# A change to a kernel

A Trainium2 kernel in raw Bass. Each change is traced through the code before it is run; then its result is given, and at the end why.

## The inputs

From the reference program:

~~~python
kernel_name = 'mk_gnn_preln_d2_gnn_r16_6123b6'
~~~

The reference program's inputs, by name, type and shape:

~~~text
x: float32 [3125, 256]
src: int32 [100000]
dst: int32 [100000]
edge_weight: float32 [100000]
L0_gnn_W1: float32 [256, 256]
L0_gnn_b1: float32 [256]
L0_gnn_g1: float32 [256]
L0_gnn_be1: float32 [256]
L0_gnn_W2: float32 [256, 256]
L0_gnn_b2: float32 [256]
L0_gnn_g2: float32 [256]
L0_gnn_be2: float32 [256]
L0_gnn_Wp: float32 [256, 256]
L0_gnn_bp: float32 [256]
L1_gnn_W1: float32 [256, 512]
L1_gnn_attn_l1: float32 [8, 64]
L1_gnn_attn_r1: float32 [8, 64]
L1_gnn_W2: float32 [512, 256]
L1_gnn_attn_l2: float32 [1, 256]
L1_gnn_attn_r2: float32 [1, 256]
~~~

## The kernel

This version passes the check below. Parts that the changes do not touch are left out, as marked.

~~~python
from contextlib import ExitStack
import concourse.bass as bass
from concourse import mybir
F32 = mybir.dt.float32
I32 = mybir.dt.int32
BF16 = mybir.dt.bfloat16
F8 = mybir.dt.float8e4
ALU = mybir.AluOpType
ACT = mybir.ActivationFunctionType
AX = mybir.AxisListType.X
P = 128
N = 3125
NB = 25
NP = NB * P
# ... lines 15 to 25 left out
GW = 20 * P
D = 256
BIG = 1.0e30
EPS = 1e-5
# ... lines 30 to 36 stand in the diff
SB = 16
NSL = 13
SL0 = 8
SW = NSL * P
RB = 3
NPAIR = 392
NHEX = 49
HX = NB * 64
# ... lines 45 to 57 left out
    def inc(self, name=None):
        self.n += 1
        if name is not None:
            self.at[name] = self.n
        return self.sem, 1
    def last(self):
        return self.sem, self.n
# ... lines 65 to 127 left out
for name_ in (["bcast chunks", "bcast chunks 2", "bcast windows", "regs"] + [("slot table", n_) for n_ in range(12)] + ["pas", "counts"]
# ... lines 129 to 131 left out
def program(nc, x, src, dst, ew, w1, b1, g1, be1, w2, b2, g2, be2, wp, bp,
            gw1, al1, ar1, gw2, al2, ar2, out):
    ctx = ExitStack()
    with ctx:
        def sb(name, shape, dt=F32):
            return ctx.enter_context(nc.sbuf_tensor(name, shape, dt))
        def sem(name):
# ... lines 139 to 145 stand in the diff
        tab_d = dram("tab_d", [N1, 3 * P], I32)
        edp_d = dram("edp_d", [EP + 2], I32)
        trlo_d = dram("trlo_d", [16 * NG, P], BF16)
        trhi_d = dram("trhi_d", [16 * NG, P], BF16)
# ... lines 150 to 160 stand in the diff
        mid = sb("mid", [P, 2 * J + 2048])
        negh, negt = mid[:, 0:J], mid[:, J:2 * J]
        ndl = mid[:, 2 * J:2 * J + 1024].rearrange("p (u n) -> p u n", u=2)
        srci = mid[:, 2 * J + 1024:].bitcast(I32).rearrange("p (u n) -> p u n", u=2)
# ... lines 165 to 177 left out
        ones = sb("ones", [P, P])
# ... lines 179 to 183 left out
        pidx = sb("pidx", [P, 1])
        kidx = sb("kidx", [P, 1])
        small = sb("small", [P, 512])
# ... lines 187 to 194 stand in the diff
        rstd = sb("rstd", [P, NB])
        nmr = sb("nmr", [P, NB])
        nmu = sb("nmu", [P, NB])
# ... lines 198 to 200 left out
        den = sb("den", [P, NB, 8])
# ... lines 202 to 212 left out
        ps = ctx.enter_context(nc.psum_tensor("ps", [P, 8 * 512], F32))
        def bank(i):
            return ps[:, 512 * i:512 * (i + 1)]
        pbig = [ps[:, 1024 * i:1024 * (i + 1)] for i in range(3)]
        tp = [bank(4), bank(5)]
        mp = [bank(6), bank(7)]
# ... lines 219 to 221 left out
        def col(ap, w):
            return bc(ap.rearrange("p (k o) -> p k o", o=1), [P, ap.shape[1], w])
        def every(ap, n):
            return bc(ap.rearrange("p (o d) -> p o d", o=1), [P, n, ap.shape[1]])
        a1f = a1[:, :, :].rearrange("p b n -> p (b n)")
        exps_ps = bank(7)[:, 0:128].rearrange("p (q w) -> p q w", q=8)
# ... lines 228 to 233 stand in the diff
        zrow = a3[0:1, 4000:4512]
        last = a3[0:1, 5500:5500 + 3 * P].bitcast(I32)
        junk = a3[:, 4600:4600 + N1]
        srows = a0[:, 0:3 * SW].bitcast(I32).rearrange("p (k w) -> p k w", k=NSL)
        srowf = a0[:, 0:3 * SW].rearrange("p (k w) -> p k w", k=NSL)
        s_int = a0[:, 3 * SW:4 * SW].bitcast(I32)
        s_far = a0[:, 3 * SW:4 * SW]
        s_lo = a0[:, 4 * SW:5 * SW]
        s_hi = a0[:, 5 * SW:6 * SW].bitcast(I32)
        s_code = a0[:, 6 * SW:7 * SW]
        t_lo, t_code = (a4[:, S // 2 * i:S // 2 * (i + 1)].bitcast(BF16) for i in range(2))
# ... lines 245 to 248 left out
        iox = oh[:, :, :, :].rearrange("p a b c -> p (a b c)")[:, 0:P * SG // 2].bitcast(BF16).rearrange("p (d s) -> p d s", s=SG)
        ohr = a0[:, 0:RB * SB * P // 2].bitcast(BF16).rearrange("p (r g d s) -> p r g d s", r=RB, g=SB // SG, s=SG)
        mvr = a0[:, RB * SB * P // 2:RB * SB * (P + 4 * WC) // 2].bitcast(BF16).rearrange("p (r g k d s) -> p r g k d s", r=RB, k=4, g=SB // SG, s=SG)
        stage = a3[:, 0:4 * HX].rearrange("p (u k n) -> p u k n", u=2, k=2)
        piece = [a0[:, PC * u:PC * (u + 1)] for u in range(NPC)]
        asmall = a0[:, PC * NPC:PC * NPC + HX]
        a6 = a0[:, PC * NPC + HX:13000]
# ... lines 256 to 271 left out
        trb = [a4[:, o:o + 448].bitcast(BF16).rearrange("p (g e) -> p g e", e=P) for o in (0, 448)]
        rows2f = a6[:, 0:3072]
        rows2 = rows2f.bitcast(I32).rearrange("p (k u w) -> p k u w", k=4, u=2)
        rf2 = a4[:, 896:1920].rearrange("p (k w) -> p k w", k=4)
        ytw, ytf = a6[:, 0:256], a6[:, 256:512]
# ... lines 277 to 288 stand in the diff
        msmall = a4[:, 0:HX]
        coef = [wts[:, 512 * i:512 * (i + 1)] for i in range(R2)]
        rows_d = [a1f[:, 3200 * i:3200 * (i + 1)] for i in range(2)]
        el2 = a1f[:, 0:J].rearrange("p (j h) -> p j h", h=1)
# ... lines 293 to 304 left out
        elv = a0[:, 0:JH * 8]
        ers = [a0[:, 6400:6400 + JH * 8], a1f[:, JH * 8:2 * JH * 8]]
        fvs = a1f[:, 0:JH * 8]
        ctm = a4[0:8, 0:4 * (P + 1)].rearrange("p (k n) -> p k n", k=4)
        def ysl(slot, K=2):
            return yt[:, :, :].rearrange("p u n -> p (u n)")[:, P * K * slot:P * K * (slot + 1)]
# ... lines 311 to 322 left out
        mx_out, msmall_in, src2_in = (sem(n) for n in ("mx_out", "msmall_in", "src2_in"))
# ... lines 324 to 340 left out
        act_gelu, act_norm, act_keep, act_exp = (sem(n) for n in ("act_gelu", "act_norm", "act_keep", "act_exp"))
        pe_look, pe_carry = sem("pe_look"), sem("pe_carry")
        head_oh, head_mm, head_add, head_mul, head_ex = (sem(n) for n in ("head_oh", "head_mm", "head_add", "head_mul", "head_ex"))
        act_elu, act_heads2 = sem("act_elu"), sem("act_heads2")
        pool_clear, pool_own = sem("pool_clear"), sem("pool_own")
        act_own = sem("act_own")
        V = Steps(sem("vector_step"))
# ... lines 348 to 362 left out
        def vector(e):
            regs = [e.alloc_register(f"vb{i}") for i in range(4)]
            def plan(sh, n, top, o, ci, name):
# ... lines 366 to 379 left out
                e.tensor_scalar(nbs, bs, -128.0, None, ALU.mult).then_inc(*V.inc())
                e.tensor_tensor(cs, sio[:, 0:n], bs, ALU.subtract).then_inc(*V.inc())
# ... lines 382 to 385 left out
            def fold(g, at, k, i, n, c, H):
                e.wait_ge(*V.last())
                e.tensor_tensor(ftmp[:, 0:n], g[:, k, 0:n], at[:, i, :], ALU.mult).then_inc(*V.inc())
# ... lines 389 to 414 left out
            for k in range(0, NSL, 2):
                e.tensor_scalar(junk, pbig[0][:, 0:N1], sio[:, k:k + 1], None, ALU.is_le, ALU.add, accum_out=cs[:, k:k + 1]).then_inc(*V.inc())
                e.wait_ge(*V.last())
                e.tensor_copy(smalli[:, k:k + 1], cs[:, k:k + 1]).then_inc(*V.inc(("slot chunks", k)))
                e.wait_ge(*V.last())
            e.wait_ge(pe_prep, PREP["bcast windows"])
            for k in range(4):
                e.wait_ge(*V.last())
                e.tensor_scalar(junk, pbig[1][:, 0:N1], wio[:, k:k + 1], None, ALU.is_lt, ALU.add, accum_out=cw[:, k:k + 1]).then_inc(*V.inc())
            e.wait_ge(*V.last())
            e.wait_ge(act_chunks, 2 * (NSL // 2))
            e.tensor_tensor(vs, sio[:, :], cs, ALU.subtract).then_inc(*V.inc())
            e.tensor_tensor(cw, cw, wio[:, :], ALU.add).then_inc(*V.inc())
            e.wait_ge(*V.last())
            e.tensor_scalar(m4v, vs, -float(WIN), None, ALU.mult).then_inc(*V.inc())
# ... lines 430 to 440 left out
            e.scalar_tensor_tensor(out=vs, in0=vs, scalar=float(W2), in1=bkf, op0=ALU.mult, op1=ALU.add).then_inc(*V.inc("slot numbers"))
# ... lines 442 to 495 left out
            def job(name):
# ... lines 497 to 519 left out
                elif kind == "histogram":
# ... lines 521 to 527 left out
                    e.tensor_tensor(ohh[:, u, 0:jn, :], every(iotab[:, 0:NB], jn), col(hib[:, j0:j0 + jn], NB), ALU.is_equal).then_inc(*V.inc(("histogram", g)))
# ... lines 529 to 534 left out
                elif kind == "kidx":
                    e.tensor_scalar(small[:, 480:483], ioc[:, 1:4], 25.0, None, ALU.mult).then_inc(*V.inc())
# ... lines 537 to 541 left out
                    e.scalar_tensor_tensor(out=kidx[:, :], in0=small[:, 488:489], scalar=-25.0, in1=pidx[:, :],
                                           op0=ALU.mult, op1=ALU.add).then_inc(*V.inc("kidx"))
# ... lines 544 to 554 left out
                elif kind == "neg":
# ... lines 556 to 559 left out
                    elif name[1] == 1:
                        e.wait_ge(*V.last())
                        e.tensor_scalar(negh[:, :], negh[:, :], BIG, -BIG, ALU.mult, ALU.add).then_inc(*V.inc())
                        e.tensor_scalar(negt[:, :], negt[:, :], BIG, -BIG, ALU.mult, ALU.add).then_inc(*V.inc())
# ... lines 564 to 575 left out
                elif kind == "count":
                    if name[1] == 0:
                        e.wait_ge(*V.last())
                        e.memset(cnt, 0.0).then_inc(*V.inc())
                        e.tensor_scalar(small[:, 32:32 + NB], ioc[:, 0:NB], float(P), -0.5, ALU.mult, ALU.add).then_inc(*V.inc("thresholds"))
# ... lines 581 to 583 left out
                elif kind == "counts":
                    e.wait_ge(counts_act, NB - SPLIT)
                    e.wait_ge(*V.last())
                    e.tensor_scalar(small[:, SPLIT:NB], small[:, 64 + SPLIT:64 + NB], float(J), 0.5, ALU.add, ALU.mult).then_inc(*V.inc("counts"))
# ... lines 588 to 591 left out
                elif kind == "turned":
                    w, part = name[1:]
                    o = (slo, shi)[w]
                    if part == 0:
# ... lines 596 to 603 left out
                        e.tensor_copy(o, sti).then_inc(*V.inc(("parts", w)))
# ... lines 605 to 622 left out
                elif kind == "ndl":
                    e.wait_ge(pe_prep, PREP[name])
                    e.tensor_scalar(ndl[:, name[1], :], mp[1][:, :], -1.0, None, ALU.mult).then_inc(*V.inc(name))
# ... lines 626 to 629 left out
            def conv(number, name, o):
# ... lines 631 to 633 left out
                if name == "stats":
# ... lines 635 to 637 left out
                    e.tensor_tensor(h, bank(5)[:, 0:D], vec[:, ib, :], ALU.add).then_inc(*V.inc(("product free", number, o)))
                    e.wait_ge(*V.last())
                    stats(b, h, ("mv", number, o))
                elif name == "gelu":
                    e.wait_ge(scaled, SCALED[number, "stats", o])
                    e.scalar_tensor_tensor(out=h, in0=h, scalar=nmu[:, b:b + 1], in1=vec[:, ib + 1, :], op0=ALU.add, op1=ALU.mult).then_inc(*V.inc())
                    e.wait_ge(*V.last())
                    e.scalar_tensor_tensor(out=h, in0=h, scalar=rstd[:, b:b + 1], in1=vec[:, ib + 2, :],
                                           op0=ALU.mult, op1=ALU.add).then_inc(*V.inc(("h", number, o)))
                elif name == "residual":
                    e.wait_ge(pe_project, o + 1)
                    e.tensor_tensor(xres[:, b, :], xres[:, b, :], bank(6)[:, 0:D], ALU.add).then_inc(*V.inc(("x", o)))
                    e.wait_ge(*V.last())
                    stats(b, xres[:, b, :], ("mv", 3, o))
                elif name == "keep":
                    e.wait_ge(pe_features, o + 1)
                    eb = bank(0)[:, 0:16] if o >= TAILED else bank(6)[:, D:D + 16]
# ... lines 655 to 664 left out
            for t in range(max(CONV1) + 1):
# ... lines 666 to 668 left out
                if t == 4:
                    e.wait_ge(small_in, 16)
                    d = asmall[:, SMALL * (NB - 1):SMALL * NB]
                    e.tensor_tensor(d, d, ident[:, 0:SMALL], ALU.add).then_inc(*V.inc("own rows of the last"))
# ... lines 673 to 676 left out
            e.wait_ge(hist_mm, NG)
            e.tensor_copy(deg[:, :], mp[0][:, 0:NB]).then_inc(*V.inc("deg"))
            e.wait_ge(tr_out, 64)
# ... lines 680 to 686 stand in the diff
                e.wait_ge(*V.last())
                e.tensor_tensor_scan(small[:, 32:32 + NB], ones[:, 0:NB], small[:, 0:NB], 0.0, ALU.mult, ALU.add).then_inc(*V.inc())
                e.wait_ge(*V.last())
                e.tensor_tensor(small[:, 64:64 + NB], small[:, 32:32 + NB], small[:, 0:NB], ALU.subtract).then_inc(*V.inc())
                e.wait_ge(*V.last())
                e.tensor_tensor(small[:, 64:64 + NB], small[:, 64:64 + NB], mp[0][:, 32:32 + NB], ALU.add).then_inc(*V.inc("deg read"))
                e.tensor_scalar(small[:, 96:96 + NB], deg[:, :], 0.0, 1.0e6, ALU.is_equal, ALU.mult).then_inc(*V.inc())
# ... lines 694 to 697 left out
            def one_hots(g):
# ... lines 699 to 702 left out
                e.tensor_scalar(obo[:, u, 0:16 * P], obb[:, u, 0:16 * P], pidx[:, :], None, ALU.is_equal, saturate=False).then_inc(*V.inc())
                e.tensor_scalar(obo[:, u, 16 * P:GW], obb[:, u, 16 * P:GW], kidx[:, :], None, ALU.not_equal, saturate=False).then_inc(*V.inc(("one hots", g)))
            def own_blocks():
                nb = small[:, 0:400].bitcast(BF16).rearrange("p (t h b) -> p t h b", t=4, h=8)
                e.tensor_scalar(nb, bc(ident[:, 0:100].rearrange("p (t o b) -> p t o b", t=4, o=1), [P, 4, 8, NB]),
                                -BIG, None, ALU.mult).then_inc(*V.inc())
# ... lines 709 to 723 left out
            def tables(H, el_sb, r):
# ... lines 725 to 729 left out
                e.tensor_tensor(r, el, tv[0], ALU.subtract).then_inc(*V.inc())
# ... lines 731 to 733 left out
                e.tensor_tensor(r, r, tv[1], ALU.subtract).then_inc(*V.inc())
                e.wait_ge(*V.last())
                e.tensor_copy(tv[2], r).then_inc(*V.inc(("look", H)))
            def found(H, i, to):
# ... lines 738 to 740 left out
                pp = pbig[i % 3 if H == 1 else RING["look", i][0]][:, 0:per * stride].rearrange("p (t w) -> p t w", w=stride)
# ... lines 742 to 744 left out
            def border():
                t = a0[:, 9800:10000].rearrange("p (h b) -> p h b", h=8)
# ... lines 747 to 749 left out
                e.tensor_reduce(bcol[:, :], t, AX, ALU.max).then_inc(*V.inc("border col"))
            def er_sweeps(pause):
# ... lines 752 to 760 left out
                V.at["er col"] = V.n
                MARK["er col"] = SLOT[0]
# ... lines 763 to 769 left out
                e.scalar_tensor_tensor(out=bmax[:, :], in0=bmax[:, :], scalar=0.2, in1=bmax[:, :], op0=ALU.mult, op1=ALU.max).then_inc(*V.inc())
# ... lines 771 to 782 left out
            def leaky(u, c0, c1):
# ... lines 784 to 790 left out
                e.scalar_tensor_tensor(out=o[:, xx:y], in0=o[:, xx:y], scalar=0.2, in1=o[:, xx:y],
                                       op0=ALU.mult, op1=ALU.max).then_inc(*V.inc(("leaky", u)))
# ... lines 793 to 797 left out
            def largest(u, pause, s=0):
# ... lines 799 to 825 left out
                for i, (xx, y) in enumerate(((0, hf), (hf, JH * 8))):
                    e.tensor_tensor(fvs[:, xx:y], o[:, xx:y], fvs[:, xx:y], ALU.subtract).then_inc(*V.inc(("less max", u, i)))
                    yield
                MARK["less max", u] = SLOT[0]
            def first_half():
# ... lines 831 to 866 left out
                e.memset(acc1[:, 0:3136], 0.0).then_inc(*V.inc("acc clear"))
# ... lines 868 to 892 left out
            def source_block(g):
                m = min(16, J - 16 * g)
                e.tensor_tensor(ohh2[SRC_AT[g]][:, 0:m, :], every(iotab[:, 0:NB], m), col(hib2[:, 16 * g:16 * g + m], NB), ALU.is_equal).then_inc(*V.inc())
            def attention2():
                e.memset(mxn, 0.0).then_inc(*V.inc("mxn clear"))
                e.tensor_scalar(els[:, 0, :], elr[:, :, 0], 0.8, None, ALU.mult).then_inc(*V.inc())
                e.tensor_scalar(els[:, 1, :], elr[:, :, 0], 0.2, None, ALU.mult).then_inc(*V.inc("el parts"))
                e.memset(feat2[:, :, D:D + 1], 1.0).then_inc(*V.inc("ones"))
                tables(1, elr[:, :, 0:1], a1f[:, 2000:2000 + NB].rearrange("p (h b) -> p h b", h=1))
                source_block(0)
                for g in range(NG):
# ... lines 904 to 908 left out
                    e.tensor_tensor(picked[:, g % 2, 0:m, :], pbig[g % 3][:, 0:512].rearrange("p (t w) -> p t w", w=32)[:, 0:m, 0:NB], ohh2[SRC_AT[g]][:, 0:m, :],
                                    ALU.mult).then_inc(*V.inc(("found", 1, g)))
# ... lines 911 to 925 left out
                def node_rows(k):
# ... lines 927 to 931 left out
                    e.scalar_tensor_tensor(out=mxn[:, c], in0=mxn[:, c], scalar=0.2, in1=mxn[:, c], op0=ALU.mult, op1=ALU.max).then_inc(*V.inc())
                    e.wait_ge(*V.last())
                    e.tensor_tensor(rn[:, 0, c], er, mxn[:, c], ALU.subtract).then_inc(*V.inc())
                    e.scalar_tensor_tensor(out=rn[:, 1, c], in0=er, scalar=0.2, in1=mxn[:, c], op0=ALU.mult, op1=ALU.subtract).then_inc(*V.inc(("node rows", k)))
                def node_row(k):
                    w = min(512, NP - 512 * k)
                    e.wait_ge(rows2_mm, 2 * NTH2[k])
                    e.tensor_copy(rows_d[1][:, 512 * k:512 * k + w], bank(4 * (k % 2) + 1)[:, 0:w]).then_inc(*V.inc(("row of nodes", k)))
                def argument(t):
# ... lines 941 to 944 left out
                    if hi == 0:
                        e.wait_ge(act_rows, NTH2[i % 7])
                        e.wait_ge(*V("row of nodes", i % 7))
                    e.scalar_tensor_tensor(out=coef[t % R2][:, 0:w], in0=rows_d[0][:, c0:c0 + w], scalar=els[:, 0, hi:hi + 1],
                                           in1=rows_d[1][:, c0:c0 + w], op0=ALU.add, op1=ALU.max).then_inc(*V.inc(("argument", t)))
                def coefficient(t):
                    i, hi = TILES2[t]
                    e.wait_ge(act_coef, t + 1)
                    if i < 0:
                        if hi == 0:
                            e.wait_ge(msmall_in, 16)
                        o, m = coef[t % R2][:, 0:SMALL], msmall[:, SMALL * hi:SMALL * (hi + 1)]
# ... lines 957 to 962 left out
                    e.scalar_tensor_tensor(out=o, in0=o, scalar=2.0, in1=m, op0=ALU.min, op1=ALU.mult).then_inc(*V.inc(("coefficient", t)))
                def output(i):
# ... lines 965 to 972 left out
                    for j in range(n):
                        b = b0 + j
                        e.scalar_tensor_tensor(out=xres[0:p, b, :], in0=acc[:, j, 0:D], scalar=deg[0:p, b:b + 1], in1=xres[0:p, b, :],
                                               op0=ALU.mult, op1=ALU.add).then_inc(*V.inc(("out", i)))
# ... lines 977 to 999 left out
            def add_heads(s):
                e.wait_ge(head_mm, s + 1)
                if s:
                    e.wait_ge(head_add, s)
# ... lines 1004 to 1011 stand in the diff
                if s % 4 == 0:
# ... lines 1013 to 1022 stand in the diff
                        found_b(i)
                SLOT[0] = s
                for _ in range(2 if s < max(AFTER) else 4):
                    next(steps, None)
# ... lines 1027 to 1039 stand in the diff
                    e.tensor_scalar(src2, src2, 7, None, ALU.arith_shift_right).then_inc(*V.inc())
                    e.wait_ge(*V.last())
                    e.tensor_copy(hib2, src2).then_inc(*V.inc())
                    e.wait_ge(*V.last())
                if name == "elu":
                    e.tensor_tensor(blk, blk, col(den[:, b, :], 64), ALU.mult).then_inc(*V.inc())
# ... lines 1046 to 1048 left out
                    e.tensor_scalar(o, blk, 0.0, None, ALU.min).then_inc(*V.inc(("elu", b)))
                    if b >= 6 and b - 6 < len(OWN):
                        source_block(OWN[b - 6])
                elif name == "elu2":
                    e.wait_ge(act_elu, b + 1)
                    e.scalar_tensor_tensor(out=o, in0=blk, scalar=0.0, in1=xx, op0=ALU.max, op1=ALU.add).then_inc(*V.inc(("elu2", b)))
# ... lines 1055 to 1072 left out
        for s_ in range(NS):
            uses += [("slot", s_)] + [("look", i_) for i_ in AFTER.get(s_, ())]
        RING = {use: (n_ % 3, uses[n_ - 3] if n_ >= 3 else None) for n_, use in enumerate(uses)}
        MARK, SLOT = {}, [-1]
        PEC = {name_: n_ + 1 for n_, name_ in enumerate(["er", "er in", ("max", 0), ("max in", 0), ("max", 1), ("max in", 1), "max2", "max2 in"])}
        def scalar(e):
# ... lines 1079 to 1083 left out
            for k in range(1, NSL, 2):
                e.activation(junk_a[:, 0:N1], pbig[2][:, 0:N1], ACT.Sign, bias=sioh[:, k:k + 1], scale=-1.0, accum_out=sgn[:, k:k + 1]).then_inc(*own.inc())
                e.wait_ge(*own.last())
                e.activation(smalli[:, k:k + 1], sgn[:, k:k + 1], ACT.Copy, bias=N1 / 2, scale=0.5).then_inc(act_chunks, 1)
                e.activation(small[:, 128 + k:129 + k], sgn[:, k:k + 1], ACT.Copy, bias=N1 / 2, scale=0.5).then_inc(act_chunks, 1)
            e.wait_ge(x_in[0], 16)
            for b in range(NB):
# ... lines 1091 to 1093 left out
                e.activation(junk_a[:, 0:D], xres[:, b, :], ACT.Copy, accum_out=mv[:, b, 0:1]).then_inc(*own.inc())
            e.wait_ge(*own.last())
            e.activation(nmu[:, :], mv[:, :, 0], ACT.Copy, scale=-1.0 / D).then_inc(act_stat, 1)
# ... lines 1097 to 1101 left out
            for n in range(1, 12, 2):
                kk, i = divmod(n, 3)
                w = min(512, S - 512 * kk)
                e.wait_ge(pe_prep, PREP["slot table", n])
                e.activation((t_lo, t_code, t_w)[i][:, 512 * kk:512 * kk + w], bank((5 + n) % 8)[:, 0:w], ACT.Copy).then_inc(act_table, 1)
# ... lines 1107 to 1113 left out
            for p in range(NPAIR):
# ... lines 1115 to 1119 left out
                pair = bank(p % 8)[:, 0:2 * W2].rearrange("p (w n) -> p w n", w=2)
                o = stage[:, u, :, :].rearrange("p k (h v) -> p k h v", h=NB)[:, :, :, 8 * w:8 * w + 8].rearrange("p k h (w d) -> p w (k h) d", w=2)
                e.reg_alu(ends, ereg[p % 4], 1, ALU.max)
                e.wait_ge(slot_done, ends)
                e.activation(o, pair.rearrange("p w (h d) -> p w h d", h=2 * NB), ACT.Copy).then_inc(window_out, 1)
                e.wait_ge(window_out, p + 1)
                e.activation(pair, bc(mzero[:, :].rearrange("p (a b) -> p a b", a=1), [P, 2, W2]), ACT.Copy).then_inc(window_free, 1)
            def copy_turned(stage_, name, b, y, shift, src_bank):
                n = TURN[stage_, name, b]
                e.wait_ge(pe_turn, n + 1)
                e.activation(y, src_bank[:, 0:y.shape[1]], ACT.Copy, bias=shift).then_inc(act_y, 1)
            for number, steps in ((1, CONV1), (2, CONV2)):
                for t in range(max(steps) + 1):
                    if t % NB == 0 and 0 < t <= STEPS:
                        i = t // NB - 1
                        done = acc_count(number, i)
                        for f in range(2):
# ... lines 1137 to 1139 left out
                            e.activation(yt[:, f, :], bank(2 * (i % 2) + f), ACT.Copy).then_inc(act_acc, 1)
                        if i == 0:
                            e.wait_ge(acc_done, done + 3)
                            e.wait_ge(*V("ys pad"))
                            e.activation(ys[:, :, 0:SMALL], bank(4 if number == 1 else 7)[:, 0:2 * SMALL].rearrange("p (f d) -> p f d", f=2),
                                         ACT.Copy).then_inc(act_acc, 1)
                    for name, o in steps[t]:
# ... lines 1147 to 1163 left out
                            copy_turned(2, name, o, ytf, 0.0, tp[0])
                        elif name == "keep":
                            u = o % 4
                            e.wait_ge(pe_features, o + 1)
# ... lines 1168 to 1176 stand in the diff
                                if name[1] == 0:
                                    e.wait_ge(*V("thresholds"))
                                for b in (SPLIT + 2 * name[1], SPLIT + 2 * name[1] + 1):
                                    if b > SPLIT:
# ... lines 1181 to 1189 left out
            for s in range(NS):
                so = s % 4
                for k in range(2):
# ... lines 1193 to 1198 left out
                    e.activation(oht[:, k, :], iota[:, :], ACT.Abs, bias=ndl[:, k, s:s + 1]).then_inc(*own.inc())
                    e.wait_ge(*own.last())
                    e.activation(oh[:, so, k, :], oht[:, k, :], ACT.Relu, bias=1.0, scale=-1.0).then_inc(head_oh, 1)
                if s == MARK["less max", 1] + 4:
                    exps(1)
            for name, b in HEADS2:
# ... lines 1205 to 1212 left out
                elif name == "keep":
                    pb = bank(PB3[b % 4])
                    e.wait_ge(pe_heads2, b + 1)
                    e.activation(feat2[:, b, 0:D], pb[:, 0:D], ACT.Copy).then_inc(act_heads2, 1)
                    e.activation(elr[:, b, 0:2], pb[:, D:D + 2], ACT.Copy).then_inc(act_heads2, 1)
            def node_row(k):
                w = min(512, NP - 512 * k)
                e.wait_ge(rows2_mm, 2 * NTH2[k] - 1)
                e.activation(rows_d[0][:, 512 * k:512 * k + w], bank(4 * (k % 2))[:, 0:w], ACT.Copy).then_inc(act_rows, 1)
# ... lines 1222 to 1228 left out
        def tensor(e):
# ... lines 1230 to 1236 left out
            for i, r in ((0, thr), (2, thr), (1, vlast)):
                e.matmul(pbig[i][:, 0:512], ones[0:1, :], r[:, 0:512], start=True, stop=True)
                e.matmul(pbig[i][:, 512:N1], ones[0:1, :], r[:, 512:N1], start=True, stop=True).then_inc(pe_prep, 1)
            vs, pf = small[:, 144:144 + NSL], small[:, 176:176 + NSL]
            e.wait_ge(*V("slot numbers"))
            e.transpose(bank(4)[0:NSL, 0:P], vs, ident[:, :])
            e.transpose(bank(4)[0:NSL, P:2 * P], pf, ident[:, :])
            e.transpose(bank(4)[0:4, 2 * P:3 * P], small[:, 192:196], ident[:, :]).then_inc(pe_prep, 1)
            for n in range(12):
                kk, i = divmod(n, 3)
                if n == 0:
                    e.wait_ge(*V("regs"))
                    e.wait_ge(*V("slot sources", 0))
                elif n == 1:
                    e.wait_ge(*V("slot codes", 0))
                elif n == 6:
                    e.wait_ge(*V("slot sources", 1))
                elif n == 7:
                    e.wait_ge(*V("slot codes", 1))
                if n >= 8 and n % 2:
                    e.wait_ge(act_table, (n - 8) // 2 + 1)
                elif n >= 8:
                    e.wait_ge(*V("slot table", n - 8))
# ... lines 1260 to 1263 left out
            e.wait_ge(*V("slot table", 10))
            e.wait_ge(act_table, 6)
            for i in range(8):
                e.matmul(bank(i), ones[0:1, :], zrow, start=True, stop=True).then_inc(window_free, 1)
# ... lines 1268 to 1369 left out
            def job(name):
# ... lines 1371 to 1383 left out
                elif kind == "counts":
                    e.wait_ge(*V("counts"))
                    e.wait_ge(*V("pas"))
                    e.matmul(mp[1][:, 0:NB], ones[:, :], cnt, start=True, stop=True).then_inc(pe_prep, 1)
                elif kind == "turned":
# ... lines 1389 to 1392 left out
                    e.wait_ge(*V("parts", w))
# ... lines 1394 to 1419 left out
            e.matmul(mp[0][:, 0:NB], ones[:, :], deg[:, :], start=True, stop=True).then_inc(pe_prep, 1)
# ... lines 1421 to 1429 left out
            def look(H, i):
# ... lines 1431 to 1436 left out
                b, before = (i % 3, ("look", i - 3) if i >= 3 else None) if H == 1 else RING["look", i]
                pp = pbig[b][:, 0:per * stride].rearrange("p (t w) -> p t w", w=stride)
# ... lines 1439 to 1443 left out
                if before is not None:
                    e.wait_ge(*(V("found", H, before[1]) if before[0] == "look" else (head_add, before[1] + 1)))
# ... lines 1446 to 1452 left out
            def carry(u):
                e.wait_ge(V.sem, V.at["max col", u])
# ... lines 1455 to 1463 left out
            def first_half():
                for i in range(LOOKS_A):
                    look(8, i)
                    if i == MARK["er col"] + 2:
                        e.wait_ge(V.sem, V.at["er col"])
# ... lines 1469 to 1482 left out
            def attention2():
                for i in range(len(LOOKUPS[1])):
                    look(1, i)
                e.wait_ge(*V("max2 col"))
# ... lines 1487 to 1493 left out
                def rows_of_nodes(k):
                    e.wait_ge(*V("node rows", k))
                    for i in range(2):
                        for j in blocks_of(k):
                            m = e.matmul(bank(4 * (k % 2) + i)[:, P * (j - 4 * k):P * (j - 4 * k + 1)], bc(rn[:, i, j:j + 1], [P, P]), ident[:, :],
# ... lines 1499 to 1501 left out
                for t, (i, hi) in enumerate(TILES2):
# ... lines 1503 to 1510 left out
                    for j in range(4 if i >= 0 else 1):
                        p = P if i >= 0 else SMALL
                        m = e.matmul(bank(u + j)[0:p, 0:D + 1], coef[t % R2][:, P * j:P * j + p], feat2[:, hi, :], start=(hi == 0), stop=(hi == NB - 1))
                    m.then_inc(coef_mm, 1)
            first_half()
            for s in range(NS):
                r, so = s % NR, s % 4
                b, before = RING["slot", s]
# ... lines 1519 to 1528 stand in the diff
                if s == MARK["max col", 1]:
                    carry(1)
                if s == MARK["max ct", 1]:
                    carry_in(1)
            e.wait_ge(head_add, NS)
            for name, b in HEADS2:
# ... lines 1535 to 1538 left out
                elif name == "product":
# ... lines 1540 to 1542 left out
                    multiply(bank(PB3[b % 4])[:, 0:D + 2], ysl(b % 2, 4), 4, gw2s, 0, D + 2, pe_heads2)
            e.wait_ge(act_heads2, 2 * NB)
            attention2()
        def gpsimd(e):
# ... lines 1547 to 1560 left out
            e.memset(ones[:, :], 1.0).then_inc(consts, 1)
# ... lines 1562 to 1569 left out
            for k in range(NSL):
                e.wait_ge(*((act_chunks, k + 1) if k % 2 else V("slot chunks", k)))
                e.indirect_dma_start(out=srows[:, k, :], out_offset=None, in_=tab_d,
                                     in_offset=bass.IndirectOffsetOnAxis(ap=smalli[:, k:k + 1], axis=0)).then_inc(srows_in[k >= SL0], 16)
            def scale(b, mark, n=1):
# ... lines 1575 to 1577 left out
                e.tensor_scalar(m, mv[:, b:b + n, 0], -1.0, None, ALU.mult).then_inc(*own.inc())
# ... lines 1579 to 1581 left out
                e.tensor_tensor(q, m, r, ALU.mult).then_inc(scaled, 1)
            for b in range(0, NB, GRP):
                r, m, q = (t[:, b:b + GRP] for t in (rstd, nmu, nmr))
                e.wait_ge(act_stat, b + GRP + 1)
                e.tensor_scalar(r, mv[:, b:b + GRP, 1], 1.0 / D, EPS, ALU.mult, ALU.add).then_inc(*own.inc())
# ... lines 1587 to 1589 left out
                e.tensor_tensor(q, m, r, ALU.mult).then_inc(scaled, 1)
            for t in range(max(CONV1) + 1):
# ... lines 1592 to 1594 left out
                for name in JOBS.get(t, ()):
                    if name == "gather rows2":
                        e.wait_ge(*V("plan2"))
                        e.wait_ge(*V("turned", 1, 2))
                        for k in range(4):
                            e.indirect_dma_start(out=rows2f[:, 768 * k:768 * (k + 1)].bitcast(I32), out_offset=None,
                                                 in_=tab_d.rearrange("(c u) w -> c (u w)", u=2),
                                                 in_offset=bass.IndirectOffsetOnAxis(ap=smalli[:, 67 + k:68 + k], axis=0)).then_inc(rows2_in, 16)
# ... lines 1603 to 1617 left out
            def gather_heads(s):
# ... lines 1619 to 1621 left out
                for k in range(2):
                    e.indirect_dma_start(out=hrows[2 * r + k], out_offset=None, in_=t2,
                                         in_offset=bass.IndirectOffsetOnAxis(ap=srci[:, k, s:s + 1], axis=0)).then_inc(gh_in[r], 16)
# ... lines 1625 to 1627 left out
            e.memset(acc1[:, 3136:6400], 0.0).then_inc(pool_clear, 1)
            e.wait_ge(*V("leaky", 0))
            e.memset(acc1[:, 6400:], 0.0).then_inc(pool_clear, 1)
# ... lines 1631 to 1634 left out
            for n, k in enumerate(ROWS2):
                if n >= 2:
                    e.wait_ge(*V("row of nodes", ROWS2[n - 1]))
# ... lines 1638 to 1640 left out
        def sync(e):
# ... lines 1642 to 1680 left out
            for h in range(NHEX):
                e.wait_ge(window_out, 8 * (h + 1))
                e.dma_start(at_d[h, :, :], stage[:, h % 2, 0, :]).then_inc(at_out[h % 2], 16)
                e.dma_start(mt_d[h, :, :], stage[:, h % 2, 1, :]).then_inc(at_out[h % 2], 16)
# ... lines 1685 to 1698 left out
            for u in range(2):
                e.wait_ge(at_out[u], 32 * len(range(u, NHEX, 2)))
            e.dma_start(asmall, at_d[NHEX - 1, :, :]).then_inc(small_in, 16)
# ... lines 1702 to 1732 left out
            def one_hots_in(g):
# ... lines 1734 to 1736 left out
                e.dma_start(obb[:, u, 0:16 * P], trlo_d[16 * g:16 * g + 16, :].rearrange("j e -> (j e)").rearrange(
                    "(o n) -> o n", o=1).to_broadcast([P, 16 * P])).then_inc(ob_in[u], 16)
                for t in range(4):
                    e.dma_start(obb[25 * t:25 * t + 25, u, 16 * P:GW].rearrange("k (q e) -> k q e", e=P),
# ... lines 1741 to 1749 left out
            for t in range(max(CONV2) + 2):
                if t % 5 == 0 and (STEPS + t) // 5 - 1 + NPC < 2 * DG * 5:
                    piece_load((STEPS + t) // 5 - 1 + NPC)
                if t == 0:
                    e.wait_ge(*V("obb"))
# ... lines 1755 to 1762 left out
                for name, o in CONV2.get(t - 1, ()):
                    if name == "keep":
# ... lines 1765 to 1768 left out
                        e.wait_ge(act_keep, o + 1)
                        e.dma_start(t2[ORDER[o] * P:(ORDER[o] + 1) * P, :], staged[:, o % 4, :]).then_inc(st_out[o % 4], 16)
# ... lines 1771 to 1793 left out
            for s in range(NS):
                q = s % 8
                if s >= 8 and s % 4 == 0:
                    e.wait_ge(head_ex, s // 4 - 1)
# ... lines 1798 to 1803 left out
                if s == EH // CH:
                    e.wait_ge(exs_out, 64)
                c = e.snap(chunk_regs[s % 4], min_val=0, max_val=NC - 1)
                e.dma_start(exb[:, q, :], ex_d[bass.ds(c, 1), :, :].rearrange("o p f -> (o p) f")).then_inc(ex_in[q], 16)
# ... lines 1808 to 1814 stand in the diff
                    e.wait_ge(*V("coefficient", NB * (i + 1) + 5 * k + 4 - 5 * NPC))
                e.dma_start(mpiece[q % NPC].rearrange("p (x n) -> p x n", x=8),
                            mt_d[8 * i:8 * (i + 1), :, 320 * k:320 * (k + 1)].rearrange("x p n -> p x n")).then_inc(mpiece_in[q % NPC], 16)
# ... lines 1818 to 1823 stand in the diff
                if g in (20, 28, 36):
                    mpiece_load((g - 20) // 8)
            e.wait_ge(*V("largest"))
            e.dma_start(halves(mx_d.rearrange("e h -> (e h)")), columns(a1f[:, 1000:1000 + J])).then_inc(mx_out, 16)
# ... lines 1828 to 1867 left out
~~~

## The check

Each version is built for the chip and then run in the instruction-level simulator with its race detector on. The run must end, and the outputs must be finite and agree with the reference within bounds. A version can fail by a data race, a semaphore race, a deadlock, NaN or inf, wrong values, a read of memory that it has not written, or a refusal by the build. The simulator fills memory that was never written with NaN and refuses most reads of bytes that still belong to an earlier tile.

## Change 1, to the kernel above

~~~diff
--- before.py
+++ after.py
@@ -30,7 +30,8 @@
 SPLIT = 13
 GRP = 5
 NR = 10
-W1 = 520
+W1 = 512
+WA = W1 + 24
 OT = {8: 3, 1: 4}
 WIN = 4
 S = 1568
@@ -139,7 +140,7 @@
             return ctx.enter_context(nc.semaphore(name))
         def dram(name, shape, dt=F32):
             return nc.dram_tensor(name, shape, dt).ap()
-        t2 = dram("t2", [NP, 520])
+        t2 = dram("t2", [NP, W1])
         h_d = dram("h_d", [EP, 8])
         ex_d = dram("ex_d", [NC, P, 16])
         mx_d = dram("mx_d", [EP, 1])
@@ -150,11 +151,11 @@
         ot_d = dram("ot_d", [P, NG * GW], F8)
         at_d = dram("at_d", [NHEX, P, HX])
         mt_d = dram("mt_d", [NHEX, P, HX])
-        a0 = sb("a0", [P, 13000])
+        a0 = sb("a0", [P, NB * WA])
         a1 = sb("a1", [P, NB, D])
         xres = sb("xres", [P, NB, D])
         a3 = sb("a3", [P, 6400])
-        a4 = sb("a4", [P, 2080])
+        a4 = sb("a4", [P, 2048])
         a5 = sb("a5", [P, 1792])
         src_n = sb("src_n", [P, J], I32)
         dst_n = sb("dst_n", [P, J], I32)
@@ -187,8 +188,6 @@
         smalli = sb("smalli", [P, 80], I32)
         ends = sb("ends", [1, 2], I32)
         oh = sb("oh", [P, 4, 2, P])
-        oht = sb("oht", [P, 2, P])
-        exb = sb("exb", [P, 8, 16])
         yt = sb("yt", [P, 2, 512])
         stat = sb("stat", [P, NB, 6])
         mv = sb("mv", [P, NB, 2])
@@ -228,6 +227,7 @@
         firstm, lastm = a5[:, 0:J], a5[:, 896:896 + J]
         x2 = a3[:, :].rearrange("p (b n) -> p b n", n=D)
         hb = oh[:, :, :, :].rearrange("p a b c -> p a (b c)")
+        ohs = oh[:, :, :, :].rearrange("p a b c -> p (a b c)").bitcast(BF16)[:, 1::2].rearrange("p (a b c) -> p a b c", a=4, b=2)
         cnt = small[:, 0:NB]
         drow = a3[0:1, 0:N1].bitcast(I32)
         vlast, vint, thr, count1 = a3[0:1, 800:800 + N1], a3[0:1, 1600:1600 + N1].bitcast(I32), a3[0:1, 2400:2400 + N1], a3[0:1, 3200:3200 + N1]
@@ -277,12 +277,17 @@
         temp = a1[:, 0:TB, :]
         obb = a1f[:, TB * D:TB * D + 2560].bitcast(BF16).rearrange("p (u n) -> p u n", u=2)
         obo = a1f[:, TB * D + 2560:TB * D + 3840].bitcast(F8).rearrange("p (u n) -> p u n", u=2)
-        staged = a4[:, 0:2080].rearrange("p (u n) -> p u n", n=520)
+        staged = a4[:, 0:4 * W1].rearrange("p (u n) -> p u n", n=W1)
+        ex3 = a4[:, 544:928].rearrange("p (q k z h) -> p q k z h", q=8, k=2, z=3)
+        ex3b = a4[:, 544:928].bitcast(BF16)[:, 1::2].rearrange("p (q k z h) -> p q k z h", q=8, k=2, z=3)
+        exb = a4[:, 928:1056].rearrange("p (q w) -> p q w", q=8)
+        exbb = a4[:, 928:1056].bitcast(BF16)[:, 1::2].rearrange("p (q w) -> p q w", q=8)
+        oht = a4[:, 1056:1312].rearrange("p (k n) -> p k n", k=2)
         hpair = [a3[:, 2 * W1 * i:2 * W1 * (i + 1)] for i in range(6)] + [wts[:, 2 * W1 * i:2 * W1 * (i + 1)] for i in range(4)]
         hrows = [t[:, W1 * k:W1 * (k + 1)] for t in hpair for k in range(2)]
         foundb = [t.rearrange("p b w -> p (b w)")[:, 0:128] for t in (stat[:, :, :], den[:, :, :])]
         acc1 = a0[:, :]
-        a13 = acc1.rearrange("p (b h w) -> p b h w", h=8, w=65)
+        a13 = acc1.rearrange("p (b w) -> p b w", w=WA)
         etmp = a3[:, 0:4096].rearrange("p (u n) -> p u n", n=512)
         feat2 = a0[:, 0:NB * (D + 1)].rearrange("p (b w) -> p b w", w=D + 1)
         mpiece = [a0[:, 6425:6425 + PC], a0[:, 6425 + PC:6425 + 2 * PC], a3[:, 0:PC]]
@@ -680,7 +685,6 @@
             e.wait_ge(act_gelu, NB)
             e.wait_ge(*V.last())
             e.memset(obb[:, :, 16 * P:GW], 0.0).then_inc(*V.inc("obb"))
-            e.memset(staged.rearrange("p u (h w) -> p (u h) w", w=65)[:, :, 64:65], 1.0).then_inc(*V.inc("stage ones"))
             def ends_of_nodes():
                 e.wait_ge(pe_prep, PREP["deg before"])
                 e.tensor_copy(small[:, 0:NB], mp[0][:, 0:NB]).then_inc(*V.inc())
@@ -1004,8 +1008,8 @@
                 else:
                     e.wait_ge(*V("acc clear"))
                 b = block_of(e, regs, s, br)
-                d = acc1[:, bass.ds(b * W1, W1)].rearrange("p (u w) -> p u w", u=2)
-                e.tensor_tensor(d, d, pbig[RING["slot", s][0]].rearrange("p (u w) -> p u w", u=2)[:, :, 0:260], ALU.add).then_inc(head_add, 1)
+                d = acc1[:, bass.ds(b * WA, WA)]
+                e.tensor_tensor(d, d, pbig[RING["slot", s][0]][:, 0:WA], ALU.add).then_inc(head_add, 1)
             for s in range(NS):
                 r = s % NR
                 e.wait_ge(gh_in[r], 32 * (s // NR + 1))
@@ -1013,10 +1017,19 @@
                     n = min(4, NS - s)
                     for i in range(n):
                         e.wait_ge(ex_in[(s + i) % 8], 16 * (s // 8 + 1))
-                    e.tensor_copy(exps_ps[:, s % 8:s % 8 + n, :], exb[:, s % 8:s % 8 + n, :]).then_inc(head_ex, 1)
+                    q0, q1 = s % 8, s % 8 + n
+                    ex = exb[:, q0:q1, :]
+                    parts = [ex3[:, q0:q1, :, z, :] for z in range(3)]
+                    by_head = lambda t: t.rearrange("p q (k h) -> p q k h", k=2)
+                    e.tensor_tensor(parts[1], by_head(ex), by_head(exbb[:, q0:q1, :]), ALU.subtract).then_inc(*V.inc("second parts"))
+                    e.tensor_copy(parts[0], by_head(ex)).then_inc(*V.inc())
+                    e.tensor_copy(exps_ps[:, q0:q1, :], ex).then_inc(head_ex, 1)
+                    e.wait_ge(*V("second parts"))
+                    e.tensor_tensor(parts[2], parts[1], ex3b[:, q0:q1, :, 1, :], ALU.subtract).then_inc(*V.inc(("parts of ex", s // 4)))
+                    e.wait_ge(*V.last())
                     e.wait_ge(head_ex, s // 4 + 1)
                 bv = hpair[r].rearrange("p (h d) -> p h d", h=16)
-                e.tensor_tensor(bv, bv, col(exps_ps[:, s % 8, :], 65), ALU.mult).then_inc(head_mul, 1)
+                e.tensor_tensor(bv, bv, col(exps_ps[:, s % 8, :], 64), ALU.mult).then_inc(head_mul, 1)
                 if s >= 2:
                     add_heads(s - 2)
                     for i in AFTER.get(s - 2, ()):
@@ -1027,13 +1040,18 @@
             add_heads(NS - 2)
             add_heads(NS - 1)
             e.wait_ge(head_add, NS)
-            e.tensor_scalar(den[:, :, :], a13[:, :, :, 64], 1e-30, None, ALU.max).then_inc(*V.inc())
+            den3 = a13[:, :, W1:WA].rearrange("p b (z h) -> p b z h", z=3)
+            e.tensor_tensor(den[:, :, :], den3[:, :, 0], den3[:, :, 1], ALU.add).then_inc(*V.inc())
+            e.wait_ge(*V.last())
+            e.tensor_tensor(den[:, :, :], den[:, :, :], den3[:, :, 2], ALU.add).then_inc(*V.inc())
+            e.wait_ge(*V.last())
+            e.tensor_scalar(den[:, :, :], den[:, :, :], 1e-30, None, ALU.max).then_inc(*V.inc())
             e.wait_ge(*V.last())
             e.reciprocal(den[:, :, :], den[:, :, :]).then_inc(*V.inc())
             e.wait_ge(*V.last())
             for name, b in HEADS2:
                 u = 2 * (b % 4)
-                blk = a13[:, b, :, 0:64]
+                blk = a13[:, b, 0:W1].rearrange("p (h d) -> p h d", h=8)
                 o, xx = (etmp[:, u + i, :].rearrange("p (h d) -> p h d", h=8) for i in range(2))
                 if name == "elu" and b == 6:
                     e.wait_ge(src2_in, 48)
@@ -1168,9 +1186,8 @@
                             if o >= 4:
                                 e.wait_ge(st_out[u], 16 * (o // 4))
                             elif o == 0:
-                                e.wait_ge(*V("stage ones"))
-                            e.activation(staged[:, u, :].rearrange("p (h w) -> p h w", w=65)[:, :, 0:64],
-                                         bank(7).rearrange("p (h w) -> p h w", w=64), ACT.Copy).then_inc(act_keep, 1)
+                                e.wait_ge(*V("obb"))
+                            e.activation(staged[:, u, :], bank(7), ACT.Copy).then_inc(act_keep, 1)
                     if number == 1:
                         for name in JOBS.get(t, ()):
                             if name[0] == "count":
@@ -1519,10 +1536,13 @@
                 e.wait_ge(head_oh, 2 * s + 2)
                 e.wait_ge(head_mul, s + 1)
                 e.wait_ge(*(V("found", 8, before[1]) if before[0] == "look" else (head_add, before[1] + 1)))
-                for u in range(2):
-                    for k in range(2):
-                        t = e.matmul(pbig[b][:, 512 * u:512 * u + 260], oh[:, so, k, :], hrows[2 * r + k][:, 260 * u:260 * (u + 1)],
-                                     start=(k == 0), stop=(k == 1))
+                if so == 0:
+                    e.wait_ge(*V("parts of ex", s // 4))
+                for k in range(2):
+                    e.matmul(pbig[b][:, 0:W1], oh[:, so, k, :], hrows[2 * r + k], start=(k == 0), stop=(k == 1))
+                for k in range(2):
+                    t = e.matmul(pbig[b][:, W1:WA], ohs[:, so, k, :], ex3b[:, s % 8, k, :, :].rearrange("p z h -> p (z h)"),
+                                 start=(k == 0), stop=(k == 1))
                 t.then_inc(head_mm, 1)
                 for i in AFTER.get(s, ()):
                     look(8, i)
@@ -1808,7 +1828,6 @@
             natural(src2, src, src2_in)
             for u in range(4):
                 e.wait_ge(st_out[u], 16 * len(range(u, NB, 4)))
-            e.dma_start(msmall, mt_d[NHEX - 1, :, :]).then_inc(msmall_in, 16)
             def mpiece_load(q):
                 i, k = divmod(q, 5)
                 if q >= NPC:
@@ -1818,6 +1837,7 @@
             e.wait_ge(head_mm, NS)
             for g in range(3):
                 one_hots_back(1, g)
+            e.dma_start(msmall, mt_d[NHEX - 1, :, :]).then_inc(msmall_in, 16)
             e.wait_ge(*V("look", 1))
             for g in range(3, NG):
                 one_hots_back(1, g)
~~~

### Trace

1. Hunks in order.
 - `W1` becomes 512 and `WA` is 536. `t2` rows shrink to 512. `a0` becomes 25·536 = 13400 floats and `a4` 2048.
 - Separate `oht` and `exb` go. `ohs` is a bf16 view of the odd halves of `oh`.
 - `staged` is 4 × 512. `ex3`, `exb` and `oht` become `a4` columns 544:928, 928:1056 and 1056:1312. `a13` is re-pitched.
 - The memset "stage ones" goes, and its waiter takes "obb".
 - `add_heads` adds 536 columns.
 - Vector splits ex into three parts; the multiply uses width 64.
 - `den` sums three parts and `blk` takes 0:512.
 - PE issues two feature matmuls and two bf16 denominator matmuls, with one wait per four slots.
 - The `msmall` DMA moves behind `head_mm`.

2. Space per partition: `a0` gains 400 floats, `a4` loses 32, `oht` loses 256, `exb` loses 128. The net is −16 floats, or −64 bytes. Views: 8·2·3·8 = 384 fits 544:928, 8·16 = 128 fits 928:1056, 2·128 = 256 fits 1056:1312. Six `hpair` in `a3` end at 6144 of 6400.

3. Are the new matmul operands legal? `ohs[:, so, k, :]` is [128, 128] bf16, step 2, starting 2 bytes into a word. The Trainium skill's operand alignment rule asks only for a multiple of the element size, so it holds. The moving operand has z step 16 and h step 2, which merges to 24 elements with step 2. Outputs are `pbig[b][:, 0:512]`, a full bank, and `pbig[b][:, 512:536]`, the start of the next bank. Each pair has its own `start=(k == 0)` and the groups lie in different banks, so neither clears the other's bits.

4. Is the split numerically sound? The odd half of a little-endian fp32 word is its top 16 bits, a truncated bf16. Part 1 is ex minus its top half, exact in fp32; part 2 is part 1 minus its top half. PE reads the top halves of ex, part 1 and part 2: three lots of eight significant bits, covering 24. `oh` is Relu(1 − |x|) on integers, 0 or 1, and 1.0 has an exact top half. The sum equals the former ones-column denominator up to rounding.

5. Same-engine order in the split. `parts[1]` is written, then `parts[0]`, then `exps_ps`. `e.wait_ge(*V("second parts"))` precedes the read of `ex3b[..., 1, :]`, and the name was recorded just above, so it is this batch's value. `e.wait_ge(*V.last())` follows part 2. PE waits on ("parts of ex", s // 4) at so == 0, the key written when s % 4 == 0; that V count includes parts 0 and 1. The last, perhaps short, batch uses n = min(4, NS − s) and the same key.

6. Ring reuse. At s = 8 Vector overwrites q 0..3 of `ex3`, which PE read in slots 0..3. Iteration 7 ran `add_heads(5)`, whose `e.wait_ge(head_mm, s + 1)` demands 6, so slots 0..5 are finished. For `exb`, sync at s = 8 waits `head_ex` ≥ 1, carried by the third instruction of batch 0. The two earlier `exb` readers precede it on Vector, a strict FIFO in the Trainium skill's TensorE page. Part 2 does not read `exb`. A middle batch, s = 16, needs slots 8..11 done, and iteration 15 waited for 14.

7. Accumulator. `ds(b * WA, WA)` ends at 24·536 + 536 = 13400. Clears are 0:3136 ("acc clear"), 3136:6400 and `acc1[:, 6400:]`, the last reaching the new end. The addend is one PSUM input of 536 contiguous columns and one SBUF input, both legal. `den3` columns 512:536 are (z, h), matching the matmul's (z h). Each den step waits `V.last()`.

8. Could `feat2` overwrite unread `blk`? Block b of `feat2` is 257b to 257b + 257, below block b of `a13` at 536b for b ≥ 1, and inside block 0 for b = 0. It is written after that block's product. The wider pitch only adds distance.

9. Does "obb" still protect `staged`? The removed memset stood right behind `e.memset(obb...)` on the same engine, after the same `act_gelu`, `tr_out` and `V.last()` waits. Waiting on "obb" therefore carries the same predecessors, and ACT now writes all 512 columns itself. No ones column of `staged` is read any more.

10. `msmall` is `a4[:, 0:1600]` and now covers `ex3`, `exb` and `oht`. At its old place the slots could still be reading them. The new place follows `e.wait_ge(head_mm, NS)`: PE's last slot is done, it required `head_oh` (so `oht` was read) and the last parts (so `exb` was read). Its consumer waits `msmall_in` far later, and the three `one_hots_back` before it precede look 1, so no cycle shows.

11. First writes over `staged`. Slots are 0:512, 512:1024, 1024:1536, 1536:2048. `ex3` lies in slot 1, `exb` in slots 1 and 2, `oht` in slot 2. The last stores out of slots 1 and 2 are o = 21 and 22, and ACT itself waited `st_out` only to 16·5 there, not 96. For `ex3` Vector first passes `gh_in[r]`, and that gather reads rows of `t2`, hence likely follows the stores. For `exb` at s = 0 to 7 the printed sync code has only `exs_out` at one slot; its own `st_out` waits stand after the loop. For `oht` at s = 0 no printed ACT wait names `st_out`. Is either ordered?

12. `ctm`, `a4[0:8, 0:516]`, gives a partial answer. It already lay over `staged`, and its users in the first half lie ahead of `exps`, so some `st_out` wait must stand there, at least for slot 0. If that wait covers all four slots, it reaches ACT through "less max" and sync through `exs_out`, closing both accesses. `ctm` columns 512:516 now touch slot 1 too. The deciding lines are left out.

13. Weighing. Arithmetic, shapes, rings, clears and the `msmall` move all close on printed lines. The riskiest accesses are the first `exb` DMA and first `oht` write over stored `staged` rows. The likely closing order is the first-half wait on the stores that `ctm` already needed, carried on through `exps`. A race there is the one credible failure. The forecast leans narrowly to a pass.

Verdict before the run: it passes the check (chance of passing: 55 in 100).

### Result

The version passed the check. It also gave the right result on a Trainium2 chip.

## Why change 1 passed

A near version failed with a data race:

~~~text
RaceCondition: Single-core race (core 0)
WRITE(a4) without proper synchronization with prior op READ(a4) which is Activation instruction #2706, but this WRITE is only synchronized with Activation instructions through #2684. The current op is SDMA packets on HWDGE queue of SP (qSPDynamicHW) engines 0,1,2,3,4,5,6,7,8,9,10,11,12,13,14,15 (#1003 on engine 0).
Prior Instruction I-17640 : ACT Activation wait:S[act_own]>=846 out=[dt.float32@oh_set+768:[[1024, 128], [1, 128]]] in=[dt.float32@a4_set+1056:[[2048, 128], [1, 128]], 1, -1, 0] func=ActivationFunctionType.Relu  update:S[head_oh]++1
[cut]
~~~

From that version to this one:

~~~diff
--- before.py
+++ after.py
@@ -1829,5 +1829,4 @@
             for u in range(4):
                 e.wait_ge(st_out[u], 16 * len(range(u, NB, 4)))
-            e.dma_start(msmall, mt_d[NHEX - 1, :, :]).then_inc(msmall_in, 16)
             def mpiece_load(q):
                 i, k = divmod(q, 5)
@@ -1839,4 +1838,5 @@
             for g in range(3):
                 one_hots_back(1, g)
+            e.dma_start(msmall, mt_d[NHEX - 1, :, :]).then_inc(msmall_in, 16)
             e.wait_ge(*V("look", 1))
             for g in range(3, NG):
~~~

The place most likely to break is `msmall`, `a4[:, 0:HX]`, where HX = 25·64 = 1600. The change puts `ex3`, `exb` and `oht` inside those columns (544:928, 928:1056, 1056:1312), so the reload must follow every slot's use of them.

The line that keeps it right is `e.wait_ge(head_mm, NS)`, now ahead of the DMA. Before each slot's matmuls PE waits `e.wait_ge(head_oh, 2 * s + 2)`, incremented by the Relus that read `oht`. PE also waits `head_mul` and, every fourth slot, "parts of ex", which follow the reads of `exb`; its own matmuls read `ex3`.

The near version issued the DMA right after the `st_out` waits. Those order only the stores out of `staged`. Its message names an SP-queue write of `a4` against a Relu with input `a4_set+1056`, which is `oht[:, 0, :]`. The output `oh_set+768` is so = 3, k = 0. The write was ordered after Activation only through #2684, while this read is #2706.

In the kernel before the change `oht` and `exb` were separate buffers, so the waits ahead of the old place sufficed. The rule is that a DMA's overwrite of what a compute engine reads must wait for the last read's completion; it comes from the message and the code's semaphores.

The trace in hindsight. The forecast was right. Step 10 decided it: it saw that at the old place the slots "could still be reading", and closed the move with `head_mm`; the near run shows exactly that race on `oht`. No step that the verdict rests on proved false. Step 7's "Each den step waits `V.last()`" is loose: the first sum waits only `head_add`. The recounts hold: −16 floats, 13400, 1600, 516, stores o = 21 and 22, 80 against 96.

Steps 11 and 12 left open whether the first writes of `exb` and `oht` follow the stores from `staged`; the clean run settles that they are ordered. Which left-out wait does it is not shown. Step 12's wait that "must stand there" is a guess. Step 11's gather that "follows the stores" is inferred from its reading `t2`, with no wait printed, and step 8 rests on the unprinted order in `HEADS2`.

To carry over. When separate scratch buffers are folded into a region that a later DMA reloads, check that the reload waits for the last reader of each new tenant, not only for the old one.
